# A change to a kernel

A Trainium2 kernel in raw Bass. Each change is traced through the code before it is run; then its result is given, and at the end why.

## The inputs

The reference program's inputs, by name, type and shape:

~~~text
L0_attn_x: float32 [2, 1024, 128]
L0_attn_w_down_q: float32 [64, 128]
L0_attn_w_down_kv: float32 [64, 128]
L0_attn_w_up_q: float32 [1024, 64]
L0_attn_w_up_k: float32 [1024, 64]
L0_attn_w_up_v: float32 [1024, 64]
L0_attn_w_out: float32 [128, 1024]
L0_attn_ln_scale: float32 [128]
L0_attn_ln_bias: float32 [128]
L0_ffn_gate_w: float32 [128, 8]
L0_ffn_gate_b: float32 [8]
L0_ffn_w1: float32 [8, 128, 512]
L0_ffn_b1: float32 [8, 512]
L0_ffn_w2: float32 [8, 512, 128]
L0_ffn_b2: float32 [8, 128]
L0_c: float32 [2, 128]
L0_wmod: float32 [128, 768]
~~~

## The kernel

This version passes the check below. Parts that the changes do not touch are left out, as marked.

~~~python
from contextlib import ExitStack
import numpy as np
import concourse.bass as bass
from concourse import mybir
ALU = mybir.AluOpType
ACT = mybir.ActivationFunctionType
AX = mybir.AxisListType
F32 = mybir.dt.float32
F32R = mybir.dt.float32r
I32 = mybir.dt.int32
P = 128
B, S, D = 2, 1024, 128
H, DH, LAT = 16, 64, 64
NT = B * S // P
TB = S // P
HP = H // 2
NPAIR = B * HP
HALF = 512
# ... lines 19 to 22 left out
E, F = 8, 512
NSL = TB + E - 1
GS = 3
NG = B * NSL // GS
# ... lines 27 to 33 stand in the diff
WIDE_UNITS = [(1, 0), (0, 0), (1, 1), (0, 1)]
def ge(eng, sem, value):
    if value > 0:
        eng.wait_ge(sem, value)
def build(nc, t, out):
    ctx = ExitStack()
    with ctx:
        def sb(name, shape, dt=F32):
            return ctx.enter_context(nc.sbuf_tensor(name, shape, dt))
        def pb(name, shape=(P, HALF), dt=F32):
            return ctx.enter_context(nc.psum_tensor(name, list(shape), dt))
# ... lines 45 to 51 stand in the diff
        ck = sb("ck", [P, B * S], F32R)
        c_all = sb("c_all", [P, NT, LAT])
        ident = sb("ident", [P, P])
        ones = sb("ones", [P, 64])
        wmod_sb = sb("wmod_sb", [P, 6 * D])
        wd_sb = sb("wd_sb", [P, 2, 2 * LAT])
        c_col = sb("c_col", [P, B])
        c_e = sb("c_e", [P, 3, B])
        c_rep = sb("c_rep", [P, B, P])
        mod = sb("mod", [P, B, 6, D])
        lns = sb("lns", [P, 2])
        bst = sb("bst", [P, NT, 6])
        mv = sb("mv", [P, NT, 2])
        sd = sb("sd", [P, 2, NT])
        shift = sb("shift", [P, TB])
        big = sb("big", [P, 2 * S + FOLD + 4 * P + HALF + 6 * HALF + 2 * HALF])
        at = [0]
        def part(size):
            at[0] += size
            return big[:, at[0] - size:at[0]]
        rot = part(2 * S).rearrange("p (a n) -> p a n", a=2)
        w_first = part(FOLD)
        wu = part(4 * P).rearrange("p (w a c) -> p w a c", w=2, a=2)
        tmp = part(HALF)
        acc = part(6 * HALF).rearrange("p (b h n) -> p b h n", b=3, h=2)
        rr = part(2 * HALF).rearrange("p (a n) -> p a n", a=2)
# ... lines 78 to 82 left out
        q_hi = sb("q_hi", [P, 3, S], F32R)
        q_lo = sb("q_lo", [P, 3, S], F32R)
        k_hi = sb("k_hi", [P, 3, S], F32R)
        k_lo = sb("k_lo", [P, 3, S], F32R)
        hi_of, lo_of = (q_hi, k_hi), (q_lo, k_lo)
        one_row = sb("one_row", [P, P], F32R)
        neg_row = sb("neg_row", [P, 2, S], F32R)
        probs = sb("probs", [P, 4, 2, HALF])
        mx = sb("mx", [P, 2, 2, TB])
        nm = sb("nm", [P, 2, 2, 4], F32R)
        den = sb("den", [P, HALF])
        denc = sb("denc", [P, 2, 2, 4])
        rc = sb("rc", [P, 2, 2, 4])
        rc_col = sb("rc_col", [P, 2, 8])
# ... lines 97 to 108 stand in the diff
        wo_sb = p_flat[0:64, 0:H * D].rearrange("p (h d) -> p h d", h=H)
        g_tmp, g_abs = [probs[:, 2 + n, 0, :].rearrange("p (b m d) -> p b m d", b=B, m=2) for n in range(2)]
# ... lines 111 to 131 stand in the diff
        rev = sb("rev", [P, E])
        thr = sb("thr", [P, TB])
        tix = sb("tix", [P, NSL])
        again = sb("again", [P, E * TB])
        rs = sb("rs", [P, 12, TB])
        cn = sb("cn", [P, 6, E])
# ... lines 138 to 143 stand in the diff
        ps_o = pb("ps_o")
        ps_x = pb("ps_x")
        signals = {
            "cond_exp": "exp(-c) is there (scalar)",
            "cond_wide": "silu(c) as equal columns (vector)",
            "mod_product": "a part of the modulations is in PSUM (tensor)",
            "mod_copied": "and in SBUF (scalar)",
            "mod_scales": "1 is added to the scales (vector)",
            "gates": "the gates are kept away from zero (vector)",
            "residual": "a batch's x has its gated first block input (gpsimd)",
            "g_product": "half of the folded output weights is in PSUM (tensor)",
            "g_copied": "and in SBUF (scalar)",
            "g_gated": "one batch's, times its gate (gpsimd)",
            "var_ready": "variances of a batch's tokens, before the attention (vector)",
            "dev_ready": "their roots (scalar)",
            "inv_ready": "the inverse roots of batch 1's and its shifts (vector)",
            "norm0": "batch 0's x is normalised (vector)",
            "norm1": "batch 1's x is normalised (scalar)",
            "modulated": "a step of batch 1's modulation (gpsimd)",
            "tile_norm": "a tile's second normalisation, batch 0 (vector)",
            "tile_norm_1": "the same for batch 1 (scalar)",
            "features_T": "four tiles transposed (tensor)",
            "features": "and scaled and biased in SBUF (scalar)",
            "latent_product": "a part of the latents (tensor)",
            "latent_hi": "its upper bits (scalar)",
            "latent_lo": "its lower bits (batch 0: vector, batch 1: gpsimd)",
            "latent_copied": "batch 1: the whole of it is in SBUF (scalar)",
            "value_product": "a batch's latents with tokens on partitions (tensor)",
# ... lines 172 to 174 left out
            "pool_step": "gpsimd's steps that read each other",
            "vector_step": "vector's steps that read each other",
            "weights_split": "a step of the split of a pair's up projections (gpsimd)",
# ... lines 178 to 187 left out
            "max_product": "both heads' scores of 128 queries for the maxima (tensor)",
            "max_reduced": "their rows' maxima (vector)",
            "max_row": "both heads' maxima of half the queries, negated (vector)",
            "scores": "both heads' scores of a step, less the maximum (tensor)",
            "probs": "their probabilities (scalar)",
            "sums": "values times a step's probabilities, both heads (tensor)",
            "added": "a step is in the sums of probabilities (gpsimd)",
            "den_product": "a pair's denominators; half of the last pair's (tensor)",
            "den_read": "and read (scalar)",
            "den_columns": "half of the last pair's, queries on partitions (tensor)",
            "inverses": "denominators inverted (vector)",
            "sums_copied": "latent sums of half a pair are in SBUF (scalar)",
            "divided": "and divided (vector)",
            "out_product": "half a pair's share of the output (tensor)",
            "out_added": "and added to x (vector)",
            "var2_ready": "variances of batch 0's sums, then of batch 1's by halves (vector)",
            "inv2_step": "a step of batch 0's inverse roots (gpsimd)",
            "inv2_ready": "the inverse roots, batch 0's with their shifts (gpsimd)",
            "norm2_rows": "batch 0's sums normalised (scalar)",
            "norm2_scaled": "and scaled (gpsimd)",
            "norm2": "second block input: batch 0's (gpsimd), then batch 1's by halves (vector)",
            "norm2_T": "half of it transposed (tensor)",
            "norm2_features": "and in SBUF (scalar)",
            "logit_product": "a batch's logits (tensor)",
            "logits": "biased, less their maximum (vector)",
            "logit_exp": "their exponentials (scalar)",
            "counts": "running counts of the experts' tokens (vector)",
            "counts_before": "summed over partitions (tensor)",
            "weighted": "a batch's tokens times their score (vector)",
            "slots": "first a batch's slots, then its tiles' experts (vector)",
            "slots_T": "a tile of slots transposed (tensor)",
            "slots_in": "and in SBUF (scalar, then vector)",
            "hidden_product": "a tile's hidden layer (tensor)",
# ... lines 221 to 227 stand in the diff
            sem(n) for n in ("c_in", "wmod_in", "lns_in", "down_in", "rot_in", "vo_in", "gatew_in")]
        x_in = [sem(f"x_in{b}") for b in range(B)]
        up_in = sem("up_in")
        row_placed = [sem(f"row_placed{n}") for n in range(2)]
        den_cols_in, inv_out, inv_in = sem("den_cols_in"), sem("inv_out"), sem("inv_in")
        zeros_out, scattered = sem("zeros_out"), sem("scattered")
# ... lines 234 to 242 stand in the diff
            return NSTEP * p + st + 1
        def n_add(p, st):
            half, kt = divmod(st, TB)
            return 2 * (TB - 1) * p + (TB - 1) * half + max(kt, 1)
        def wait_adds(eng, p, st):
            eng.wait_ge(s["added"], n_add(p, st))
        def n_part(p, half):
            return 2 * p + half + 1
# ... lines 251 to 254 left out
        def quarter(j):
            return slice(32 * j, 32 * j + 32)
# ... lines 257 to 266 left out
        def unit_columns(q, u):
            if q < 2:
                w, half = WIDE_UNITS[u]
                return w, slice(half * HALF, (half + 1) * HALF)
            w, quarter = UNITS[u]
            return w, slice(quarter * QUART, (quarter + 1) * QUART)
        def units_of_max(q, n):
            qt, kh = 4 * (n // TB) + n % TB // 2, n % 2
            if q < 2:
                need = [WIDE_UNITS.index((0, qt // 4)), WIDE_UNITS.index((1, kh))]
            else:
                need = [UNITS.index(x) for x in ((0, qt // 2), (1, 2 * kh), (1, 2 * kh + 1))]
            return n_unit(q, max(need))
        def max_tile(n):
# ... lines 281 to 287 stand in the diff
        V_BANK = [ps_m[:, 0, :], ps_m[:, 0, :]]
        U_BANKS = [(ps_s[:, 0, :], ps_s[:, 1, :]), (ps_s[:, 2, :], ps_s[:, 3, :]), (ps_m[:, 0, :], ps_m[:, 1, :]), (ps_o[:], ps_x[:])]
        def unit_banks(q, u):
            return U_BANKS[u] if q < 2 else (ps_x[:, 0:QUART], ps_x[:, QUART:HALF])
# ... lines 292 to 294 left out
        def max_banks(q, n):
            return ps_s[:, 2 * (n % 2):2 * (n % 2) + 2, :] if q == 0 else ps_m[:]
        @block.tensor
        def _(pe):
            pe.wait_ge(s["cond_wide"], 1)
            pe.wait_ge(wmod_in, 16)
            for b in range(B):
                for n in range(2):
                    nc.tensor.matmul(ps_s[:, 2 * b + n, 0:3 * D], c_rep[:, b, :], wmod_sb[:, n * 3 * D:(n + 1) * 3 * D],
                                     start=True, stop=True).then_inc(s["mod_product"], 1)
            def folded():
                pe.wait_ge(vo_in, 32)
                for n, bank in enumerate((ps_m[:, 1, :], ps_o[:])):
# ... lines 308 to 313 left out
            def transposed(g):
                for n in range(4):
                    pe.wait_ge(s["tile_norm_1" if g >= 2 else "tile_norm"], 4 * (g % 2) + n + 1)
                    ins = nc.tensor.transpose(T_BANK[g][:, n * P:(n + 1) * P], hn[:, 4 * g + n, :], ident[:])
# ... lines 318 to 363 left out
            def score(p, st):
# ... lines 365 to 372 left out
                if 0 < p < LAST and st in (11, 15):
                    pe.wait_ge(s["out_added"], n_part(p - 1, st == 15))
                if p == LAST and st == 13:
                    pe.wait_ge(s["out_added"], n_part(p - 1, 0))
# ... lines 377 to 418 left out
            def last_outputs(half):
                pe.wait_ge(s["sums_copied"], n_part(LAST, half))
                if half == 0:
                    pe.wait_ge(s["inverses"], n_den(LAST, 0))
                pe.wait_ge(s["out_added"], n_part(LAST, half) - 1)
# ... lines 424 to 429 left out
            def outputs(p, half, bank):
                pe.wait_ge(s["divided"], n_part(p, half))
                if p % HP == 0 and half == 0:
                    pe.wait_ge(s["g_gated"], p // HP + 1)
# ... lines 434 to 469 left out
            def h2_features(b, g):
                pe.wait_ge(s["norm2"], g + 2 if b else 1)
                bank = ps_m[:, g, :] if b else ps_x[:]
                if b == 0:
                    pe.wait_ge(*lowers(LAST))
                    ge(pe, s["norm2_features"], g)
                elif g == 0:
                    pe.wait_ge(s["inverses"], n_den(LAST, 1))
                for n in range(4):
                    ins = nc.tensor.transpose(bank[:, n * P:(n + 1) * P], h2[:, TB * b + 4 * g + n, :], ident[:])
                ins.then_inc(s["norm2_T"], 1)
            def logits(b):
                pe.wait_ge(s["norm2_features"], 2 * b + 2)
                for n in range(TB):
                    ins = nc.tensor.matmul(logit_bank[b][:, n * E:(n + 1) * E], h2T[:, n * P:(n + 1) * P], gw_sb[:],
                                           start=True, stop=True)
                ins.then_inc(s["logit_product"], 1)
# ... lines 487 to 491 left out
            for p in range(NPAIR):
                for g in range(NGRP):
# ... lines 494 to 516 left out
                    if p == LAST:
# ... lines 518 to 521 left out
                        if g == 1:
                            denominators(p - 1, ps_s[:, 2, :])
                        if g == 5:
                            outputs(p - 1, 0, ps_s[:, 3, :])
# ... lines 526 to 529 left out
                    elif p > 0:
                        if g in (0, 4, 6):
                            pe.wait_ge(s["probs"], n_step(p, 2 * g + 1))
                        if g == 0:
                            denominators(p - 1, ps_s[:, 2, :])
                        if g == 4:
                            outputs(p - 1, 0, ps_s[:, 3, :])
                        if g == 6:
                            outputs(p - 1, 1, ps_s[:, 3, :])
# ... lines 539 to 541 left out
            pv(LAST, NSTEP - 1)
            den_columns(1)
            def slots_T(i, k):
                g = i // GS
# ... lines 546 to 552 stand in the diff
                    pe.wait_ge(s["slots"], 2 * (k // (NA * GS)) + 2)
                    pe.wait_ge(weights_in, 16 * E)
                expert[k] = pe.value_load(eid[0:1, k:k + 1], min_val=0, max_val=E - 1)
                pe.wait_ge(s["slots_in"], k + 1)
                pe.wait_ge(expert_in[i], 16 * (k // (2 * GS) + 1))
                ge(pe, s["hidden"], k - 1)
                for c in range(4):
                    ins = nc.tensor.matmul(ps_s[:, i % 2, c * P:(c + 1) * P], w1_sb[i][:, c * P:(c + 1) * P], xT[i % 2],
                                           start=True, stop=True)
                ins.then_inc(s["hidden_product"], 1)
            def down_e(i, k):
                pe.wait_ge(s["hidden"], k + 1)
                ge(pe, s["y_copied"], k)
                for c in range(4):
                    ins = nc.tensor.matmul(ps_s[:, 3, 0:D], hid[i % 2][:, c * P:(c + 1) * P],
                                           w2_all[:, expert[k], c * P:(c + 1) * P], start=(c == 0), stop=(c == 3 and k >= NA * GS))
# ... lines 569 to 579 stand in the diff
                        down_e((i - 1) % (2 * GS), k0 + i - 1)
                    if i in between:
# ... lines 582 to 589 stand in the diff
            down_e(2 * GS - 1, NG * GS - 1)
        @block.scalar
        def _(act):
            act.wait_ge(c_in, 16)
            nc.scalar.activation(c_e[:, 0, :], c_col[:], ACT.Exp, scale=-1.0).then_inc(s["cond_exp"], 1)
            def root(n):
                act.wait_ge(s["var_ready"], n)
                ts = slice(0, TB) if n <= 2 else slice(TB, NT)
                nc.scalar.activation(sd[:, 1, ts], sd[:, 0, ts], ACT.Sqrt).then_inc(s["dev_ready"], 1)
            root(1)
            for n in range(4):
                act.wait_ge(s["mod_product"], n + 1)
                dst = mod[:, n // 2, 3 * (n % 2):3 * (n % 2) + 3, :].rearrange("p a d -> p (a d)")
                nc.scalar.copy(dst, ps_s[:, n, 0:3 * D]).then_inc(s["mod_copied"], 1)
            def normalised(dst, src, n):
                act.wait_ge(s["inv_ready"], n + 1)
                for k in range(TB, NT):
                    ins = nc.scalar.activation(dst[:, k, :], src[:, k, :], ACT.Identity, bias=shift[:, k - TB:k - TB + 1],
                                               scale=sd[:, 0, k:k + 1])
# ... lines 609 to 612 left out
            def folded_out():
                for n, bank in enumerate((ps_m[:, 1, :], ps_o[:])):
                    act.wait_ge(s["g_product"], n + 1)
                    nc.scalar.copy(g_raw[:, n * HALF:(n + 1) * HALF], bank).then_inc(s["g_copied"], 1)
            def features(g):
# ... lines 618 to 620 left out
                nc.scalar.activation(hT[:, g * HALF:(g + 1) * HALF], T_BANK[g], ACT.Identity,
                                     bias=lns[:, 1:2], scale=lns[:, 0:1]).then_inc(s["features"], 1)
            def latent_upper(n):
# ... lines 624 to 626 left out
                nc.scalar.copy((cq, ck)[w][:, c:c + HALF], C_BANK[n]).then_inc(s["latent_hi"], 1)
                if n >= 4:
                    nc.scalar.copy(latent_raw[n - 4], C_BANK[n][64:128, :]).then_inc(s["latent_copied"], 1)
            def values_out(b):
                act.wait_ge(s["value_product"], b + 1)
                nc.scalar.copy(c_all[:, TB * b:TB * b + TB, :].rearrange("p a l -> p (a l)"), V_BANK[b]).then_inc(s["values"], 1)
            def upper(q, u):
# ... lines 634 to 637 left out
                nc.scalar.copy(hi_of[w][:, q % 3, c], unit_banks(q, u)[0]).then_inc(s["upper"], 1)
            def expo(p, st):
                act.wait_ge(s["scores"], n_step(p, st))
                n = n_step(p, st) - 4
                if n > 0:
                    act.wait_ge(s["sums"], n)
                    if n <= NSTEP * LAST:
                        wait_adds(act, *divmod(n - 1, NSTEP))
                nc.scalar.activation(probs[:, st % 4, :, :], ps_s[:, 2 * (st % 2):2 * (st % 2) + 2, :], ACT.Exp,
                                     scale=SCALE).then_inc(s["probs"], 1)
            def o_out(p, half):
                act.wait_ge(s["sums"], NSTEP * p + TB * half + TB)
                ge(act, s["out_product"], n_part(p, half) - (2 if half else 4))
                nc.scalar.copy(ou[:, buf(p, half), :], ps_o[:]).then_inc(s["sums_copied"], 1)
            def den_out(p, bank, half=0):
# ... lines 653 to 655 left out
                nc.scalar.copy(den[:], bank).then_inc(s["den_read"], 1)
# ... lines 657 to 660 left out
            def up_copy(u):
# ... lines 662 to 664 left out
                nc.scalar.copy(turn_b[u], swapped).then_inc(s["up_copied"], 1)
            def upper_1(u):
                w, c = unit_columns(1, u)
                act.wait_ge(s["pool_rotated"], u + 1)
                nc.scalar.copy(hi_of[w][:, 1, c], turn_a[u]).then_inc(s["pool_upper"], 1)
            root(3)
            normalised(h0, x_sb, 0).then_inc(s["norm1"], 1)
# ... lines 672 to 692 left out
            def h2_rows(tiles):
                act.wait_ge(s["inv2_ready"], 1)
                for k in tiles:
                    ins = nc.scalar.activation(h2[:, k, :], x_sb[:, k, :], ACT.Identity, bias=shift[:, k:k + 1],
                                               scale=sd[:, 0, k:k + 1])
                ins.then_inc(s["norm2_rows"], 1)
            def h2T_out(b, g):
                act.wait_ge(s["norm2_T"], 2 * b + g + 1)
                nc.scalar.copy(h2T[:, g * HALF:(g + 1) * HALF], ps_m[:, g, :] if b else ps_x[:]).then_inc(s["norm2_features"], 1)
            def exp_logits(b):
                act.wait_ge(s["logits"], b + 1)
                nc.scalar.activation(rt[b][:, 1, :], rt[b][:, 0, :], ACT.Exp).then_inc(s["logit_exp"], 1)
            for p in range(NPAIR):
                for g in range(NGRP):
                    if p > 0 and g == (2 if p == LAST else 1):
                        den_out(p - 1, ps_s[:, 2, :])
# ... lines 709 to 720 left out
                    if p == HP + 2 and g in (3, 4, 5, 6):
# ... lines 722 to 728 left out
            def hidden(i, k):
                act.wait_ge(s["hidden_product"], k + 1)
                ge(act, s["y_product"], k - 1)
                for c in range(4):
                    ins = nc.scalar.activation(hid[i % 2][:, c * P:(c + 1) * P], ps_s[:, i % 2, c * P:(c + 1) * P], ACT.Relu,
                                               bias=b1_sb[i][:, c:c + 1])
                ins.then_inc(s["hidden"], 1)
            def slots_out(i, k):
                act.wait_ge(s["slots_T"], k + 1)
                ge(act, s["hidden_product"], k - 1)
# ... lines 739 to 746 stand in the diff
                    slots_out((k + 1) % (2 * GS), k + 1)
                hidden(k % (2 * GS), k)
                if k:
                    y_out((k - 1) % (2 * GS), k - 1)
                if k in T_FEAT:
                    h2T_out(1, T_FEAT.index(k))
                if k == T_LOG:
                    exp_logits(1)
            for k in range(NA * GS, NG * GS):
                hidden(k % (2 * GS), k)
                if k == NA * GS:
                    y_out((k - 1) % (2 * GS), k - 1)
        @block.gpsimd
        def _(pool):
            V = nc.gpsimd
            V.memset(ident[:], 0.0).then_inc(s["pool_step"], 1)
            pool.wait_ge(s["pool_step"], 1)
            V.affine_select(out=ident[:], in_=ident[:], compare_op=ALU.not_equal, fill=1.0, base=0,
                            pattern=[[-1, P]], channel_multiplier=1).then_inc(s["tables"], 1)
# ... lines 766 to 772 stand in the diff
                            pattern=[[1, P]], channel_multiplier=-1)
            V.iota(rev[:], [[-1, E]], base=E, channel_multiplier=0, allow_small_or_imprecise_dtypes=True)
            V.iota(thr[:], [[P, TB]], base=0, channel_multiplier=0, allow_small_or_imprecise_dtypes=True)
            V.iota(tix[:], [[1, NSL]], base=0, channel_multiplier=0,
                   allow_small_or_imprecise_dtypes=True).then_inc(s["tables"], 1)
            def split(q):
# ... lines 779 to 781 left out
                tiles = lambda a: a.rearrange("p w a c -> p (w a) c")
                hi, lo, whole = tiles(wh[:, q % 2, :, :, :]), tiles(wl[:, q % 2, :, :, :]), tiles(wu[:])
                one = ones_sq[:].unsqueeze(1).to_broadcast([P, 4, P])
                V.tensor_tensor(hi, whole, one, ALU.mult).then_inc(s["weights_split"], 1)
# ... lines 786 to 789 left out
            def wide(b, m):
                return mod[:, b, m:m + 1, :].to_broadcast([P, TB, D])
            def gated(b):
                pool.wait_ge(s["g_copied"], 2)
                pool.wait_ge(s["value_product"], b + 1)
                V.tensor_tensor(g_all[:, b, :, :], g_raw.rearrange("p (j d) -> p j d", d=D),
                                mod[:, b, 2:3, :].to_broadcast([P, HP, D]), ALU.mult).then_inc(s["g_gated"], 1)
            def residual(b, step):
                tb = slice(b * TB, (b + 1) * TB)
                if step == 0:
                    pool.wait_ge(s["tile_norm_1" if b else "tile_norm"], TB)
                    V.tensor_tensor(h0[:, tb, :], h0[:, tb, :], wide(b, 2), ALU.mult).then_inc(s["residual"], 1)
                else:
                    pool.wait_ge(s["residual"], 2 * b + 1)
                    V.tensor_tensor(x_sb[:, tb, :], x_sb[:, tb, :], h0[:, tb, :], ALU.add).then_inc(s["residual"], 1)
            def modulate(step):
                hb = h0[:, TB:NT, :]
# ... lines 807 to 811 left out
                V.tensor_tensor(hb, hb, wide(1, 1 - step), (ALU.mult, ALU.add)[step]).then_inc(s["modulated"], 1)
# ... lines 813 to 816 left out
            def latent_lower(n):
# ... lines 818 to 821 left out
                V.tensor_tensor(dst, latent_raw[n - 4], dst.bitcast(F32), ALU.subtract).then_inc(s["latent_lo"], 1)
            def turn_1(u):
# ... lines 824 to 828 left out
                V.tensor_tensor(a, a, cos_sb[:, c], ALU.mult).then_inc(s["pool_turned"], 1)
                V.tensor_tensor(b, b, sin_sb[:, c], ALU.mult).then_inc(s["pool_turned"], 1)
                pool.wait_ge(s["pool_turned"], 2 * u + 2)
                V.tensor_tensor(a, a, b, ALU.add).then_inc(s["pool_rotated"], 1)
# ... lines 833 to 845 left out
            def add(p, st):
                half, kt = divmod(st, TB)
                pool.wait_ge(s["probs"], n_step(p, st))
                if kt == 1:
                    first = probs[:, (st - 1) % 4, :, :]
                    ge(pool, s["den_product"], n_den(p + half - 2))
# ... lines 852 to 854 left out
                V.tensor_tensor(acc[:, buf(p, half), :, :], first, probs[:, st % 4, :, :], ALU.add).then_inc(s["added"], 1)
            def inverse_root_0():
# ... lines 857 to 863 left out
                V.tensor_tensor(shift[:], mv[:, 0:TB, 0], v, ALU.mult).then_inc(step, 1)
                pool.wait_ge(step, 3)
                V.tensor_tensor(shift[:], zero[:, 0:TB], shift[:], ALU.subtract).then_inc(s["inv2_ready"], 1)
            def modulate_2(step):
                hb = h2[:, 0:TB, :]
# ... lines 869 to 872 left out
                V.tensor_tensor(hb, hb, wide(0, 4 - step), (ALU.mult, ALU.add)[step]).then_inc(s[("norm2_scaled", "norm2")[step]], 1)
# ... lines 874 to 876 left out
                V.tensor_tensor(v, v, half_neg[:, 0:4], ALU.pow).then_inc(s["inv2_ready"], 1)
            def scatter(b):
                pool.wait_ge(zeros_out, 16 * B)
                pool.wait_ge(s["slots"], 2 * b + 1)
# ... lines 881 to 887 stand in the diff
                        add(p, st)
                    if st == 0 and p == HP + 2:
                        inverse_root_0()
                    if st == 0 and p in (HP + 3, HP + 4):
                        modulate_2(p - HP - 3)
# ... lines 893 to 896 left out
                        latent_lower(p + 3)
                        pool.wait_ge(s["latent_lo"], p + 4)
                    if st == 0 and p < 4:
# ... lines 900 to 917 stand in the diff
            V = nc.vector
            def then(ins):
                seq[0] += 1
                ins.then_inc(s["vector_step"], 1)
                dve.wait_ge(s["vector_step"], seq[0])
# ... lines 923 to 930 left out
            def statistics(src, tiles):
                for k in tiles:
                    ins = V.bn_stats(bst[:, k, :], src[:, k, :])
                then(ins)
                for k in tiles:
                    ins = V.bn_aggr(mv[:, k, :], bst[:, k, :])
                then(ins)
                ts = slice(tiles[0], tiles[-1] + 1)
                V.tensor_scalar_add(sd[:, 0, ts], mv[:, ts, 1], EPS).then_inc(s["var_ready"], 1)
            def inverse(tiles, n):
                ts = slice(tiles[0], tiles[-1] + 1)
                dve.wait_ge(s["dev_ready"], n)
                then(V.reciprocal(sd[:, 0, ts], sd[:, 1, ts]))
                if n >= 3:
                    V.scalar_tensor_tensor(out=shift[:], in0=mv[:, ts, 0], scalar=-1.0, in1=sd[:, 0, ts],
                                           op0=ALU.mult, op1=ALU.mult).then_inc(s["inv_ready"], 1)
            def normalise(dst, src, tiles):
                for k in tiles:
                    ins = V.tensor_scalar(dst[:, k, :], src[:, k, :], mv[:, k, 0:1], sd[:, 0, k:k + 1],
                                          ALU.subtract, ALU.mult)
                    if dst is hn:
# ... lines 952 to 965 left out
            normalise(h0, x_sb, T0).then_inc(s["norm0"], 1)
# ... lines 967 to 983 left out
            def turn(q, u):
# ... lines 985 to 988 left out
                V.tensor_tensor(straight, straight, cos_sb[:, c], ALU.mult).then_inc(s["turned"], 1)
                part = tmp[:, 0:c.stop - c.start]
                ge(dve, s["rotated"], n - 1)
                V.tensor_tensor(part, swapped, sin_sb[:, c], ALU.mult).then_inc(s["turned"], 1)
                dve.wait_ge(s["turned"], 2 * n)
                V.tensor_tensor(straight, straight, part, ALU.add).then_inc(s["rotated"], 1)
# ... lines 995 to 1013 left out
            V.tensor_scalar_add(mod[:, :, 1:5:3, :], mod[:, :, 1:5:3, :], 1.0).then_inc(s["mod_scales"], 1)
# ... lines 1015 to 1018 left out
            V.scalar_tensor_tensor(out=gates, in0=g_tmp, scalar=-1.0, in1=gates,
                                   op0=ALU.add, op1=ALU.mult).then_inc(s["gates"], 1)
# ... lines 1021 to 1040 left out
            def divide(p, half):
# ... lines 1042 to 1044 left out
                V.tensor_tensor(o, o, rr[:, half, :], ALU.mult).then_inc(s["divided"], 1)
            def out_add(p, half, bank):
                dve.wait_ge(s["out_product"], n_part(p, half))
                if p % HP == 0 and half == 0:
                    dve.wait_ge(s["residual"], 2 * (p // HP) + 2)
                k = (p // HP) * TB + 4 * half
                xt = x_sb[:, k:k + 4, :]
                V.tensor_tensor(xt, xt, bank.rearrange("p (t d) -> p t d", d=D), ALU.add).then_inc(s["out_added"], 1)
# ... lines 1053 to 1055 left out
            def out_add_last(half):
                dve.wait_ge(s["out_product"], n_part(LAST, half))
# ... lines 1058 to 1066 left out
                ins.then_inc(s["out_added"], 1)
                dve.wait_ge(s["out_added"], n_part(LAST, half))
# ... lines 1069 to 1072 left out
            def block_norm(tiles):
# ... lines 1074 to 1079 left out
                ts = slice(tiles[0], tiles[-1] + 1)
                V.tensor_scalar_add(sd[:, 0, ts], mv[:, ts, 1], EPS).then_inc(s["var2_ready"], 1)
            def block_out(half):
                tiles = T1[4 * half:4 * half + 4]
                ts = slice(tiles[0], tiles[-1] + 1)
# ... lines 1085 to 1091 left out
                V.tensor_tensor(h2[:, ts, :], h2[:, ts, :], wide(3), ALU.add).then_inc(s["norm2"], 1)
# ... lines 1093 to 1097 left out
            def judge(b):
# ... lines 1099 to 1105 left out
                V.tensor_tensor(r[0], r[2], tok(rs[:, 0, :]), ALU.subtract).then_inc(s["logits"], 1)
            def choose(b):
# ... lines 1108 to 1135 left out
                V.tensor_tensor_scan(count, again[:], one_hot, 0.0, ALU.mult, ALU.add).then_inc(s["counts"], 1)
# ... lines 1137 to 1141 left out
            def find_slots(b):
# ... lines 1143 to 1155 left out
                V.tensor_scalar_add(slot[:, b * TB:(b + 1) * TB], rs[:, 0, :], -1.0).then_inc(s["slots"], 1)
# ... lines 1157 to 1159 left out
                V.tensor_scalar(eid[:, b * NSL:(b + 1) * NSL], tcount[:], float(E - 1), None, ALU.min).then_inc(s["slots"], 1)
                dve.wait_ge(s["slots"], 2 * b + 2)
            for p in range(NPAIR):
                for g in range(NGRP):
# ... lines 1164 to 1185 left out
                    if p == HP + 1:
# ... lines 1187 to 1198 left out
            out_add(p - 1, 0, ps_s[:, 3, :])
# ... lines 1200 to 1211 left out
            find_slots(1)
            def slots_out(i, k):
                dve.wait_ge(s["slots_T"], k + 1)
                dve.wait_ge(s["hidden_product"], k - 1)
# ... lines 1216 to 1223 stand in the diff
                    if i < 2 * GS - 1:
                        slots_out(i + 1, k0 + i + 1)
                    if i > i0 or not first:
                        y_out((i - 1) % (2 * GS), k0 + i - 1)
            tiles(4 * GS, True, GS)
# ... lines 1229 to 1240 stand in the diff
                ge(sp, s["weights_split"], 2 * q)
                sp.dma_start(wu[:], t["wqk"][q % HP]).then_inc(up_in, 16)
            def max_rows(q, half):
                sp.wait_ge(s["max_row"], 2 * q + half + 1)
                if q >= 2:
                    sp.wait_ge(s["scores"], n_step(q - 2, TB * half + TB - 1))
                for h in range(2):
                    for n in range(4):
                        row = neg_row[64 * h:64 * h + 1, q % 2, half * HALF + n * P:half * HALF + (n + 1) * P]
                        sp.dma_start(row.bitcast(F32), nm[:, half, h, n:n + 1].bitcast(F32)).then_inc(row_placed[half], 16)
            def den_cols(p, halves):
                sp.wait_ge(s["den_read"], n_den(p))
                ge(sp, s["inverses"], p)
# ... lines 1254 to 1257 left out
            def inv_rows(p, halves):
                sp.wait_ge(s["inverses"], p + 1)
                some = slice(halves[0], halves[-1] + 1)
                sp.dma_start(rd_dram[some].rearrange("a h (p f) -> p (a h) f", f=4),
                             rc[:, some, :, :].rearrange("p a h f -> p (a h) f")).then_inc(inv_out, 16)
            def inv_spread(p, halves):
                sp.wait_ge(inv_out, 16 * (p + 1))
                for half in halves:
# ... lines 1266 to 1271 stand in the diff
            def tokens(g):
                sp.dma_start(x_sb[:, 4 * g:4 * g + 4, :],
                             t["x"][4 * g * P:4 * (g + 1) * P, :].rearrange("(t p) d -> p t d", p=P)).then_inc(x_in[g // 2], 16)
            sp.dma_start(c_col[:], t["c_t"]).then_inc(c_in, 16)
            tokens(0)
            tokens(1)
# ... lines 1278 to 1281 left out
            tokens(2)
            tokens(3)
# ... lines 1284 to 1286 left out
            sp.dma_start(wo_sb, t["wo"]).then_inc(vo_in, 16)
            weights(1)
            sp.dma_start(gw_sb[:], t["gate_w"]).then_inc(gatew_in, 16)
            sp.dma_start(gb_sb[:], t["gate_b"].to_broadcast([P, E])).then_inc(gatew_in, 16)
# ... lines 1291 to 1297 stand in the diff
            max_rows(0, 1)
            weights(3)
            for p in range(NPAIR):
                if p > 0:
                    max_rows(p, 1)
                    if p == LAST:
                        sp.wait_ge(s["rotated"], all_units(LAST))
                        sp.wait_ge(s["weights_split"], 2 * NPAIR)
                        sp.wait_ge(s["g_gated"], B)
                        expert_weights(0, E)
                    den_cols(p - 1, (0, 1))
                    inv_rows(p - 1, (0, 1))
                    inv_spread(p - 1, (0, 1))
                if p < LAST:
# ... lines 1312 to 1352 stand in the diff
    cos = np.concatenate([np.cos(freqs), np.cos(freqs)], -1)[:, ::2].T
    sin = np.concatenate([np.sin(freqs), np.sin(freqs)], -1)[:, ::2].T
    return (np.ascontiguousarray(np.concatenate([cos] * 4), dtype=np.float32),
            np.ascontiguousarray(np.concatenate([-sin, sin] * 2), dtype=np.float32))
def layout(i):
    def up(w):
        w = np.asarray(w).reshape(HP, 2, DH // 2, 2, LAT).transpose(0, 4, 1, 3, 2)
        w = np.stack([w, w[:, :, :, ::-1]], 2).reshape(HP, LAT, 2, P)
# ... lines 1361 to 1363 left out
    return {
        "x": f(i["L0_attn_x"]).reshape(B * S, D),
# ... lines 1366 to 1373 left out
        "wo": f(np.asarray(i["L0_attn_w_out"]).T.reshape(H, DH, D).transpose(1, 0, 2)),
        "gate_w": f(i["L0_ffn_gate_w"]), "gate_b": f(i["L0_ffn_gate_b"]).reshape(1, E),
        "expert_w2": f(np.asarray(i["L0_ffn_w2"]).reshape(E, 4, P, D).transpose(0, 2, 1, 3).reshape(E, P, 4 * D)),
        "experts": f(np.concatenate([np.asarray(i["L0_ffn_w1"]),
                                     np.asarray(i["L0_ffn_b1"]).reshape(E, 4, P).transpose(0, 2, 1),
                                     np.broadcast_to(np.asarray(i["L0_ffn_b2"])[:, None, :], (E, P, D))], 2)),
# ... lines 1380 to 1391 left out
~~~

## The check

Each version is built for the chip and then run in the instruction-level simulator with its race detector on. The run must end, and the outputs must be finite and agree with the reference within bounds. A version can fail by a data race, a semaphore race, a deadlock, NaN or inf, wrong values, a read of memory that it has not written, or a refusal by the build. The simulator fills memory that was never written with NaN and refuses most reads of bytes that still belong to an earlier tile.

## Change 1, to the kernel above

~~~diff
--- before.py
+++ after.py
@@ -27,7 +27,7 @@
 NA = NG // B
 FOLD = H // 2 * D + F // P + D
 WROW = F + F // P + D
-PARTS = [(0, 4), (4, 8), (8, 12), (12, 15), (15, 16)]
+ROW = D + 4
 EPS = 1e-5
 SCALE = 0.125
 UNITS = [(1, 0), (1, 1), (0, 0), (1, 2), (1, 3), (0, 1), (0, 2), (0, 3)]
@@ -45,7 +45,8 @@
         def sem(name):
             return ctx.enter_context(nc.semaphore(name))
         x_sb = sb("x_sb", [P, NT, D])
-        h0 = sb("h0", [P, NT, D])
+        h0_row = sb("h0", [P, NT, ROW])
+        h0 = h0_row[:, :, 0:D]
         hn = sb("hn", [P, NT, D])
         hT = sb("hT", [P, B * S])
         cq = sb("cq", [P, B * S], F32R)
@@ -97,12 +98,12 @@
         head_row = sb("head_row", [P, 2])
         ou = sb("ou", [P, 3, HALF])
         h2T = sb("h2T", [P, S])
-        moe = sb("moe", [P, 4 * GS + 2, D])
+        xs_row = sb("xs_row", [P, 2, GS, ROW])
+        moe = sb("moe", [P, 2 * GS + 2, D])
         hid_sb = sb("hid_sb", [P, 2, HALF])
         rt_sb = sb("rt_sb", [P, 12, TB * E])
         rd_dram = nc.dram_tensor("rd_dram", [2, 2, HALF], F32, kind="Internal").ap()
-        xs_dram = [nc.dram_tensor(f"xs_dram{b}", [NSL * P, D], F32, kind="Internal").ap() for b in range(B)]
-        ys_dram = [nc.dram_tensor(f"ys_dram{b}", [NSL * P, D], F32, kind="Internal").ap() for b in range(B)]
+        xs_dram = [nc.dram_tensor(f"xs_dram{b}", [NSL * P, ROW], F32, kind="Internal").ap() for b in range(B)]
         flat = lambda a: a.rearrange("p a n -> p (a n)")
         p_flat = probs[:].rearrange("p s h n -> p (s h n)")
         wuv_sb = w_first[0:64, 0:H * LAT].rearrange("p (h l) -> p h l", h=H)
@@ -111,21 +112,21 @@
         g_raw = w_first[:, 0:HP * D]
         turn_a = [hid_sb[:, n, :] for n in range(2)] + [rr[:, 0, :], acc[:, 2, 0, :]]
         turn_b = [h2T[:, n * HALF:(n + 1) * HALF] for n in range(2)] + [rr[:, 1, :], acc[:, 2, 1, :]]
-        latent_raw = [moe[:].rearrange("p a d -> p (a d)")[64:128, n * HALF:(n + 1) * HALF] for n in range(3)]
+        latent_raw = [moe[:].rearrange("p a d -> p (a d)")[64:128, n * HALF:(n + 1) * HALF] for n in range(2)]
+        latent_raw.append(xs_row[:].rearrange("p g t d -> p (g t d)")[64:128, 0:HALF])
         latent_raw.append(rt_sb[:].rearrange("p a d -> p (a d)")[64:128, 0:HALF])
         g_all = hT[:].rearrange("p (b j d) -> p b j d", b=B, d=D)
-        h2, xw, yg = hn, h0, hn
+        h2, xw = hn, h0
         w1_sb = [ring[:, i, 0:F] for i in range(2 * GS)]
         b1_sb = [ring[:, i, F:F + F // P] for i in range(2 * GS)]
         b2_sb = [ring[:, i, F + F // P:WROW] for i in range(2 * GS)]
-        xs = moe[:, 0:2 * GS, :].rearrange("p (g t) d -> p g t d", g=2)
-        ys = moe[:, 2 * GS:4 * GS, :].rearrange("p (g t) d -> p g t d", g=2)
-        xT = [moe[:, 4 * GS + n, :] for n in range(2)]
+        ys = moe[:, 0:2 * GS, :]
+        xT = [moe[:, 2 * GS + n, :] for n in range(2)]
         hid = [hid_sb[:, n, :] for n in range(2)]
         rt = [rt_sb[:], wmod_sb[:].rearrange("p (a n) -> p a n", a=12)]
         gw_sb = sb("gw_sb", [P, E])
         gb_sb = sb("gb_sb", [P, E])
-        zero = sb("zero", [P, D])
+        zero = sb("zero", [P, ROW])
         tri = sb("tri", [P, P])
         ones_sq = sb("ones_sq", [P, P])
         half_neg = sb("half_neg", [P, TB])
@@ -138,6 +139,7 @@
         cmp3 = sb("cmp3", [P, E, NSL])
         tcount = sb("tcount", [P, NSL])
         slot = sb("slot", [P, NT], I32)
+        token = sb("token", [P, B * NSL], I32)
         eid = sb("eid", [P, B * NSL], I32)
         ps_s = pb("ps_s", (P, 4, HALF))
         ps_m = pb("ps_m", (P, 2, HALF))
@@ -221,7 +223,8 @@
             "hidden": "with bias and relu (scalar)",
             "y_product": "a tile's outputs (tensor)",
             "y_copied": "and in SBUF (scalar, then vector with b2)",
-            "done": "a part of the result (vector)",
+            "y_scaled": "times the gate (gpsimd, then vector)",
+            "token_ids": "the tokens of a group's slots (gpsimd)",
         }
         s = {n: sem("s_" + n) for n in signals}
         c_in, wmod_in, lns_in, down_in, rot_in, vo_in, gatew_in = [
@@ -234,9 +237,8 @@
         group_in = [sem(f"group_in{n}") for n in range(2)]
         weights_in = sem("weights_in")
         expert_in = [sem(f"expert_in{n}") for n in range(2 * GS)]
-        group_out = [sem(f"group_out{n}") for n in range(2)]
-        gathered = [sem(f"gathered{g}") for g in range(len(PARTS))]
-        result_out = sem("result_out")
+        placed = [sem(f"placed{n}") for n in range(2 * GS)]
+        base_out = [sem(f"base_out{b}") for b in range(B)]
         block = ctx.enter_context(nc.Block())
         LAST = NPAIR - 1
         def n_step(p, st):
@@ -281,7 +283,7 @@
             return 4 * (n // TB) + n % TB // 2, n % 2
         def rows(h):
             return slice(64 * h, 64 * h + 64)
-        T_FEAT, T_LOG, T_CN = (0, 2), 3, 7
+        T_FEAT, T_LOG, T_CN, T_SCAT = (0, 2), 3, 6, 7
         T_BANK = [ps_s[:, 0, :], ps_s[:, 1, :], ps_m[:, 0, :], ps_m[:, 1, :]]
         C_BANK = [ps_s[:, 2, :], ps_s[:, 3, :], ps_s[:, 0, :], ps_s[:, 1, :],
                   ps_m[:, 0, :], ps_m[:, 1, :], ps_o[:], ps_x[:]]
@@ -546,7 +548,7 @@
                 if i % GS == 0:
                     pe.wait_ge(group_in[g % 2], 16 * (k // (2 * GS) + 1))
                 ge(pe, s["slots_in"], k)
-                nc.tensor.transpose(ps_s[:, 2, 0:P], xs[:, g % 2, i % GS, :], ident[:]).then_inc(s["slots_T"], 1)
+                nc.tensor.transpose(ps_s[:, 2, 0:P], xs_row[:, g % 2, i % GS, 0:D], ident[:]).then_inc(s["slots_T"], 1)
             expert = {}
             def up_e(i, k):
                 if k % (NA * GS) == 0:
@@ -569,11 +571,13 @@
                 if k < NA * GS:
                     ins = nc.tensor.matmul(ps_s[:, 3, 0:D], ones_sq[0:1, :], b2_sb[i][0:1, :], start=False, stop=True)
                 ins.then_inc(s["y_product"], 1)
-            def tiles(k0, lead=True, follow=True, between={}):
+            def tiles(k0, lead=True, follow=True, inside={}, between={}):
                 if lead:
                     slots_T(0, k0)
                 for i in range(2 * GS):
                     up_e(i, k0 + i)
+                    if i in inside:
+                        inside[i]()
                     if i < 2 * GS - 1 or follow:
                         slots_T((i + 1) % (2 * GS), k0 + i + 1)
                     if i or k0:
@@ -582,8 +586,8 @@
                         between[i]()
             slots_T(0, 0)
             last_outputs(1)
-            tiles(0, lead=False, between={T_FEAT[0]: lambda: h2_features(1, 0), T_FEAT[1]: lambda: h2_features(1, 1),
-                                          T_LOG: lambda: logits(1)})
+            tiles(0, lead=False, inside={T_LOG: lambda: logits(1)},
+                  between={T_FEAT[0]: lambda: h2_features(1, 0), T_FEAT[1]: lambda: h2_features(1, 1)})
             tiles(2 * GS, lead=False, between={T_CN - 2 * GS: lambda: counts_before(1)})
             for g2 in range(2, NG // 2):
                 tiles(g2 * (2 * GS), lead=g2 > 2, follow=False)
@@ -739,8 +743,8 @@
                 nc.scalar.copy(xT[i % 2], ps_s[:, 2, 0:P]).then_inc(s["slots_in"], 1)
             def y_out(i, k):
                 act.wait_ge(s["y_product"], k + 1)
-                ge(act, group_out[i // GS], 16 * (k // (2 * GS)))
-                nc.scalar.copy(ys[:, i // GS, i % GS, :], ps_s[:, 3, 0:D]).then_inc(s["y_copied"], 1)
+                ge(act, placed[i], 16 * (k // (2 * GS)))
+                nc.scalar.copy(ys[:, i, :], ps_s[:, 3, 0:D]).then_inc(s["y_copied"], 1)
             slots_out(0, 0)
             for k in range(NA * GS):
                 if k + 1 < NA * GS:
@@ -766,7 +770,9 @@
             V.memset(ones_sq[:], 1.0)
             V.memset(half_neg[:], -0.5)
             V.memset(again[:], 1.0).then_inc(s["pool_step"], 1)
-            V.memset(zero[:], 0.0).then_inc(s["pool_step"], 1)
+            V.memset(zero[:, 0:D], 0.0)
+            V.memset(zero[:, D:ROW].bitcast(I32), 1 << 20).then_inc(s["pool_step"], 1)
+            V.iota(h0_row[:, :, D:ROW].bitcast(I32), [[P, NT], [0, ROW - D]], base=0, channel_multiplier=1)
             pool.wait_ge(s["pool_step"], 3)
             V.memset(again[:].rearrange("p (e t) -> p e t", e=E)[:, :, 0:1], 0.0)
             V.affine_select(out=tri[:], in_=ones_sq[:], compare_op=ALU.is_gt, fill=0.0, base=0,
@@ -881,7 +887,7 @@
                 pool.wait_ge(s["weighted"], b + 1)
                 for k in range(b * TB, (b + 1) * TB):
                     nc.gpsimd.indirect_dma_start(out=xs_dram[b], out_offset=bass.IndirectOffsetOnAxis(ap=slot[:, k:k + 1], axis=0),
-                                                 in_=xw[:, k, :], in_offset=None).then_inc(scattered, 16)
+                                                 in_=h0_row[:, k, :], in_offset=None).then_inc(scattered, 16)
             for p in range(LAST):
                 for st in range(NSTEP):
                     if st % TB:
@@ -900,18 +906,37 @@
                         residual(p // 2, p % 2)
                     if st == 0 and p == 4:
                         gated(1)
+            def token_ids(g):
+                pool.wait_ge(group_in[g % 2], 16 * (g // 2 + 1))
+                V.tensor_copy(token[:, GS * g:GS * g + GS],
+                              xs_row[:, g % 2, :, D].bitcast(I32)).then_inc(s["token_ids"], 1)
+            def place(k):
+                i = k % (2 * GS)
+                pool.wait_ge(s["token_ids"], k // GS + 1)
+                pool.wait_ge(s["y_scaled"], k + 1)
+                nc.gpsimd.indirect_dma_start(out=out, out_offset=bass.IndirectOffsetOnAxis(ap=token[:, k:k + 1], axis=0),
+                                             in_=ys[:, i, :], in_offset=None, bounds_check=NT * P - 1, oob_is_err=False,
+                                             compute_op=ALU.add).then_inc(placed[i], 16)
+            def scale(k):
+                pool.wait_ge(s["y_copied"], k + 1)
+                y = ys[:, k % (2 * GS), :]
+                V.tensor_tensor(y, y, mod[:, 0, 5, :], ALU.mult).then_inc(s["y_scaled"], 1)
             scatter(0)
             inverse_root(0)
+            token_ids(0)
+            token_ids(1)
             inverse_root(1)
-            scatter(1)
-            for b in range(B):
-                groups = NG // B * (b + 1)
-                for n in range(2):
-                    pool.wait_ge(group_out[n], 16 * ((groups + 1 - n) // 2))
-                for k in range(b * TB, (b + 1) * TB):
-                    nc.gpsimd.indirect_dma_start(out=yg[:, k, :], out_offset=None, in_=ys_dram[b],
-                                                 in_offset=bass.IndirectOffsetOnAxis(ap=slot[:, k:k + 1], axis=0)
-                                                 ).then_inc(gathered[[k < n1 for _, n1 in PARTS].index(True)], 16)
+            pool.wait_ge(base_out[0], 16)
+            for k in range(NG * GS):
+                if k == T_SCAT:
+                    scatter(1)
+                if k == NA * GS:
+                    pool.wait_ge(base_out[1], 16)
+                if k < NA * GS:
+                    scale(k)
+                place(k)
+                if k % GS == 1 and k // GS + 2 < NG:
+                    token_ids(k // GS + 2)
         @block.vector
         def _(dve):
             seq = [0]
@@ -1216,8 +1241,10 @@
                 V.tensor_copy(xT[i % 2], ps_s[:, 2, 0:P]).then_inc(s["slots_in"], 1)
             def y_out(i, k):
                 dve.wait_ge(s["y_product"], k + 1)
-                ge(dve, group_out[i // GS], 16 * (k // (2 * GS)))
-                V.tensor_tensor(ys[:, i // GS, i % GS, :], ps_s[:, 3, 0:D], b2_sb[i], ALU.add).then_inc(s["y_copied"], 1)
+                ge(dve, placed[i], 16 * (k // (2 * GS)))
+                V.tensor_tensor(ys[:, i, :], ps_s[:, 3, 0:D], b2_sb[i], ALU.add).then_inc(s["y_copied"], 1)
+                dve.wait_ge(s["y_copied"], k + 1)
+                V.tensor_tensor(ys[:, i, :], ys[:, i, :], mod[:, 1, 5, :], ALU.mult).then_inc(s["y_scaled"], 1)
             def tiles(k0, first, i0=0):
                 slots_out(i0, k0 + i0)
                 for i in range(i0, 2 * GS):
@@ -1229,12 +1256,6 @@
             for g2 in range(3, NG // 2):
                 tiles(g2 * (2 * GS), False)
             y_out(2 * GS - 1, NG * GS - 1)
-            for g, (n0, n1) in enumerate(PARTS):
-                ts = slice(n0, n1)
-                dve.wait_ge(gathered[g], 16 * (n1 - n0))
-                then(V.tensor_tensor(yg[:, ts, :], yg[:, ts, :],
-                                     mod[:, n0 // TB, 5:6, :].to_broadcast([P, n1 - n0, D]), ALU.mult))
-                V.tensor_tensor(x_sb[:, ts, :], x_sb[:, ts, :], yg[:, ts, :], ALU.add).then_inc(s["done"], 1)
         @block.sync
         def _(sp):
             def weights(q):
@@ -1266,6 +1287,10 @@
                     for h in range(2):
                         sp.dma_start(rr[64 * h:64 * h + 64, half, :],
                                      rd_dram[half, h:h + 1, :].to_broadcast([64, HALF])).then_inc(inv_in, 16)
+            def base(b):
+                sp.wait_ge(s["out_added"], n_part(HP * (b + 1) - 1, 1))
+                sp.dma_start(out[b * S:(b + 1) * S, :].rearrange("(t p) d -> p t d", p=P),
+                             x_sb[:, b * TB:(b + 1) * TB, :]).then_inc(base_out[b], 16)
             def expert_weights(e0, e1):
                 for e in range(e0, e1):
                     sp.dma_start(w2_all[:, e, :], t["expert_w2"][e]).then_inc(weights_in, 16)
@@ -1291,7 +1316,7 @@
             sp.wait_ge(s["tables"], 2)
             for b in range(B):
                 sp.dma_start(xs_dram[b].rearrange("(t p) d -> p t d", p=P),
-                             zero[:].unsqueeze(1).to_broadcast([P, NSL, D])).then_inc(zeros_out, 16)
+                             zero[:].unsqueeze(1).to_broadcast([P, NSL, ROW])).then_inc(zeros_out, 16)
             weights(2)
             sp.wait_ge(s["constants"], 1)
             max_rows(0, 0)
@@ -1312,41 +1337,37 @@
                     max_rows(p + 1, 0)
                 if p + 4 <= LAST:
                     weights(p + 4)
+                if p == HP + 1:
+                    base(0)
             def expert_data(g, par, i):
                 k = g * GS + i
                 ge(sp, s["y_copied"], k - 2 * GS + 1)
                 e = sp.value_load(eid[0:1, k:k + 1], min_val=0, max_val=E - 1)
                 sp.dma_start(ring[:, par * GS + i, :], t["experts"][e]).then_inc(expert_in[par * GS + i], 16)
-            def slot_rows(dram, g):
-                b = g // NA
-                return dram[b][(g - b * NA) * (GS * P):(g - b * NA + 1) * (GS * P), :].rearrange("(t p) d -> p t d", p=P)
             def slots_in(g, par):
+                b, n = divmod(g, NA)
                 ge(sp, s["slots_T"], GS * (g - 1))
-                sp.wait_ge(scattered, 16 * TB * (g // NA + 1))
-                sp.dma_start(xs[:, par, :, :], slot_rows(xs_dram, g)).then_inc(group_in[par], 16)
-            def store(g, par):
-                sp.wait_ge(s["y_copied"], GS * (g + 1))
-                sp.dma_start(slot_rows(ys_dram, g), ys[:, par, :, :]).then_inc(group_out[par], 16)
+                ge(sp, s["token_ids"], g - 1)
+                sp.wait_ge(scattered, 16 * TB * (b + 1))
+                rows = xs_dram[b][n * (GS * P):(n + 1) * (GS * P), :].rearrange("(t p) d -> p t d", p=P)
+                sp.dma_start(xs_row[:, par, :, :], rows).then_inc(group_in[par], 16)
             def group(g, par):
                 expert_data(g, par, 0)
                 slots_in(g, par)
                 expert_data(g, par, 1)
                 expert_data(g, par, 2)
-                if g >= 2:
-                    store(g - 2, par)
+                if g == 1:
+                    base(1)
             sp.wait_ge(s["divided"], n_part(LAST - 1, 1))
             sp.wait_ge(s["slots"], 2)
             for g in range(NG):
                 if g == NA:
                     sp.wait_ge(s["slots"], 4)
                 group(g, g % 2)
-            store(NG - 2, 0)
-            store(NG - 1, 1)
-            for g, (n0, n1) in enumerate(PARTS):
-                sp.wait_ge(s["done"], g + 1)
-                sp.dma_start(out[n0 * P:n1 * P, :].rearrange("(t p) d -> p t d", p=P),
-                             x_sb[:, n0:n1, :]).then_inc(result_out, 16)
-            sp.wait_ge(result_out, 16 * len(PARTS))
+            for n in range(2 * GS):
+                sp.wait_ge(placed[n], 16 * (NG // 2))
+            for b in range(B):
+                sp.wait_ge(base_out[b], 16)
 def tables():
     inv_freq = 1.0 / 10000.0 ** (np.arange(0, DH, 2, dtype=np.float32) / DH)
     freqs = np.outer(np.arange(S, dtype=np.float32), inv_freq)
~~~

### Trace

1. The hunks in diff order.
 - `ROW = D + 4` is 132; PARTS goes.
 - `h0_row` is [128,16,132]; h0 is its first 128 columns.
 - `xs_row` is new, [128,2,3,132]; moe shrinks from 14 to 8 rows; xs_dram rows widen to 132; ys_dram goes.
 - latent_raw is re-aliased: two pieces in moe, one in xs_row. ys is 6 rows of moe, xT the other 2.
 - zero widens; `token` [128,30] I32 is new.
 - Signals `y_scaled` and `token_ids`, semaphores placed[6] and base_out[2] come; done, group_out, gathered, result_out go.
 - T_CN goes from 7 to 6, T_SCAT is 7, `logits(1)` moves to `inside`.
 - Tensor: the transpose reads `xs_row`. Scalar: y_out waits on placed.
 - Pool: memset of sentinels, iota of token ids, wider scatter, then token_ids, scale, place.
 - Vector: y_out also multiplies by the gate; the final sum goes.
 - Sync: base(b) writes x to out; slots_in waits on token_ids; store and the result loop go; the tail waits on placed and base_out.

2. Token ids. The iota pattern `[[P, NT], [0, ROW - D]]` with channel_multiplier 1 gives 128·n + p, the row of out. Normalisation, residual and weighting use h0, which stops at column 127. The sentinel 1<<20 exceeds `NT * P - 1` = 2047, so padding rows are dropped by `oob_is_err=False`. pool_step still reaches 3, since only the second memset of zero increments it. The iota is followed by the tables increment on the same queue, long before the scatter reads it.

3. Aliases. moe has 8·128 = 1024 columns, exactly two latent pieces; xs_row has 792, enough for 512. Could latent_lower still be reading when slots_in writes xs_row? slots_in waits `scattered`, and the pool issues the scatter after its latent_lower work. ys and xT are written only after a transposed group, hence later still. The net growth is 256 + 3168 − 3072 + 16 + 120 = 488 bytes per partition; the total cannot be formed.

4. xs_row reuse. slots_in(2) waits slots_T ≥ 3 and token_ids ≥ 1, so both readers of group 0 are done; slots_in(9) waits 24 and 8, covering group 7. The pool produces ids 0 and 1 first, then id 2 at k=1, 3 at k=4, 4 at k=7, 5 at k=10, and 9 at k=22. Each group_in increment is thus behind the earlier group's two waits. Ids below 2^20 plus the sentinel copy exactly.

5. base. base(0) waits out_added ≥ n_part(7,1) = 16, base(1) waits 32; no printed line writes those x rows afterwards. Pool waits base_out[0] before k=0 and base_out[1] before k=15. base(1) may run beside place(0..14), but those hold tokens 0–1023 while base(1) writes rows 1024–2047. Each token has one slot, so the adds hit distinct rows, and the DMA guidance in the Trainium skill against accumulating beside another access of the same bytes is kept. The accumulate is issued from GpSimd, the engine it requires.

6. Could scatter(1) at k=7 deadlock? Pool reaches it after place(6), which needs y_copied ≥ 7, which needs down_e(6). PE runs counts_before(1) at k=6 before that. Its counts come from vector after exp_logits(1) at act's k=3, whose input logits(1) is issued in PE's trip 3 before slots_T(4). act's slots_out(4) waits on that slots_T, and h2T_out(1,1) was done at act's k=2. y_out(6) on act waits placed[0] ≥ 16, from place(0), with nothing circular. The logit_bank line is left out and is not guessed at.

7. Slot reuse of ys. y_out(6) waits placed[0] ≥ 16, y_out(15) waits placed[3] ≥ 32 (places 3 and 9), y_out(29) waits placed[5] ≥ 64 (places 5, 11, 17, 23). The final wait is 16·5 = 80 each, and 30/6 = 5 places per semaphore. These counts hold.

8. y_scaled has two incrementing engines: pool's `scale(k)` for k < 15 and vector's y_out for k ≥ 15. place waits `s["y_scaled"], k + 1`. Does anything hold vector's increment for k=15 until pool's 15 increments have landed?
 For comparison, y_copied also changes hands at 15, but PE's `ge(pe, s["y_copied"], k)` in down_e(15) requires 15 before y_product reaches 16, which vector awaits. That closes y_copied.
 For y_scaled, vector's y_out(15) waits on y_product ≥ 16, on `ge(dve, placed[i], 16 * (k // (2 * GS)))` = placed[3] ≥ 32, and on y_copied ≥ 16.

9. Follow those waits back. y_product 16 needs y_copied 15, that is act's y_out(14), which needs placed[2] ≥ 32: places 2 and 8. Likewise y_out(13) needs place 7, y_out(12) place 6, y_out(11) place 5, y_out(10) place 4. Tile 15's input, slots_in(5), needs token_ids ≥ 4 (pool k=7's copy is the fifth, so k=4 suffices) and scattered 256 (pool k=7). expert_data for k=15 needs y_copied ≥ 10. Vector's placed[3] ≥ 32 needs place(9). Nothing on this path needs scale(10) through scale(14).

10. A permitted run: pool has done scales 0–9 and place(9) has landed, so y_scaled is 10. act has copied tiles 10–14 and PE has produced tile 15. Vector adds b2, multiplies by the gate and increments y_scaled to 11 while pool's scale(10) is still in flight. place(10) waits for 11, and that is met by vector's tile 15. It may then send ys[:,4] before its gate is applied. The same increment can meet the waits of place(11) to place(14) as well. Vector's y_out(16) waits placed[4] ≥ 32, which bounds the lead but does not remove it. Pool issue order does not help, since the wait is precisely what orders scale(10) with the DMA that follows.

11. Remaining new semaphores: token_ids is incremented by pool alone; each placed[i] has one place in flight, since the next needs a y_out that waited for it; base_out has one increment each.

12. Weighing: addressing, aliasing, buffer reuse and the printed wait graph hold. The one open fault is the handover of y_scaled from pool to vector, where a wait can be met by different increments. It is a property of the dependence order, so a detector should see it even if timing happens to be kind; the misread of ys is its consequence. A semaphore race is forecast.

Verdict before the run: it fails with a semaphore race (chance of passing: 12 in 100).

### Result

The version failed with a semaphore race.

~~~text
SemaphoreRace: DVE (I-12172) increments semaphore 177:s_y_scaled from 15 to 16 and is not ordered after Pool (I-9671)'s wait for it >= 11, which can be met by Pool (I-9667) (incremented it to 11) and also by this update: on hardware the wait may pass after either.
~~~

## Trying a fix

Steps 8 and 10 found this: Pool's wait for `s_y_scaled` >= 11 belongs to place(10), and DVE's 15-to-16 update is y_out(15). The handover must hold that update behind all 15 Pool increments; one wait in vector's `y_out` supplies this before the multiplication.

~~~diff
--- before.py
+++ after.py
@@ -1245,4 +1245,5 @@
                 V.tensor_tensor(ys[:, i, :], ps_s[:, 3, 0:D], b2_sb[i], ALU.add).then_inc(s["y_copied"], 1)
                 dve.wait_ge(s["y_copied"], k + 1)
+                dve.wait_ge(s["y_scaled"], k)
                 V.tensor_tensor(ys[:, i, :], ys[:, i, :], mod[:, 1, 5, :], ALU.mult).then_inc(s["y_scaled"], 1)
             def tiles(k0, first, i0=0):
~~~

For k = 15 only Pool can bring the count to 15, so vector's first increment follows every counted Pool increment; later waits name vector's own. The risk is a deadlock: scale(14) needs `y_copied` 15, and token_ids(6) before it needs slots_in(6), with `slots_T` 15 and `y_copied` 13. None of these needs vector's y_out(15). What remains is a second fault, perhaps in the concurrent accumulates into `out` or in values. Chance of passing: 82 in 100.

The patched version passed the check.

The run confirms that nothing the check tests remains, including a deadlock or a second fault; the patched version was not run on a chip. The patch cures the handover. It gives up the overlap of vector's multiplication for tile 15 with Pool's last scales; after tile 15 the wait names vector's own earlier increments. Placing it before the addition in `y_out` would also order the handover (not run).

## Why change 1 failed

The rule behind the message's "can be met by", where each increment is 1 as here: an increment that a wait did not count must come after that wait or after the increments it counted. Before the change, vector applied the gate after the gathers, so no counter of scaled tiles existed.

By the Trainium skill's GPSIMD page, completion gates only what waits on the semaphore. Whether an early pass of place(10)'s wait lets ungated bytes reach `out` on a chip was not run.

The trace in hindsight. Steps 8 to 10 decided it: step 9 follows vector's path only as far as place(9), and step 10 names the wait in the message. The patched version bears out, for the simulator, what steps 4 to 7 conclude on xs_row reuse, the base writes, scatter(1) and slot reuse of ys, since it keeps those lines. Step 6 left logit_bank open because its line is left out, and step 3 could form no space total; the verdict rested on neither.

To carry over. When a change hands one counting semaphore from one engine to another partway through, check, for each wait meant for the first engine's increments, that the second engine's first increment is ordered after that wait or after the increments that the wait counts, as for `y_copied`; here a bound through buffer reuse stopped at tile 9, short of tiles 10 to 14.
